# Cross-attention, eight-expert feed-forward routing, and a sixteen-expert attention layer

A Trainium2 kernel in raw Bass, and a series of changes to it. Each change is traced through the code, then its result is given.

Five engine programs run side by side and are ordered only by semaphores; the looped ones start with `C` = 2 extra counts, so that waits of the first trips for work before the start pass. The two attention phases walk `T` = 64 tiles of 128 tokens in software-pipelined steps. Between them an expert phase walks `E0 // 2` = 4 pairs of experts, each pair as `BLOCKS` = 10 blocks of 256 routed rows. There the Sync engine loads weights and rows, the Tensor engine transposes rows into `psT` or `psP`, the Vector engine copies them to `rowsT`, and the Tensor engine forms hidden products in `psS`. The Scalar engine writes the Gelu to `hidT`, the Tensor engine forms output rows in `psR` or `psO`, the Vector engine adds `b2_sb` into `rows_out`, and the Sync engine stores them.

## The inputs

The reference program's inputs, by name, type and shape:

~~~text
x: float32 [128, 64, 128]
ctx_1024: float32 [128, 64, 128]
g_xattn: float32 [2]
g_ffn: float32 [2]
L0_xattn_Wq: float32 [128, 128]
L0_xattn_bq: float32 [128]
L0_xattn_Wk: float32 [128, 128]
L0_xattn_bk: float32 [128]
L0_xattn_Wv: float32 [128, 128]
L0_xattn_bv: float32 [128]
L0_xattn_Wo: float32 [128, 128]
L0_xattn_bo: float32 [128]
L0_ffn_Wr: float32 [128, 8]
L0_ffn_br: float32 [8]
L0_ffn_W1: float32 [8, 128, 512]
L0_ffn_b1: float32 [8, 512]
L0_ffn_W2: float32 [8, 512, 128]
L0_ffn_b2: float32 [8, 128]
L0_ffn_gamma: float32 [128]
L0_ffn_beta: float32 [128]
L0_ffn_token_mask: int32 [4, 256]
L1_ffn_sim_matrix: float32 [128, 16]
L1_ffn_gates: float32 [16]
L1_ffn_q_proj: float32 [16, 128, 128]
L1_ffn_k_proj: float32 [16, 128, 128]
L1_ffn_v_proj: float32 [16, 128, 128]
L1_ffn_o_proj: float32 [16, 128, 128]
~~~

## The kernel

This version passes the check below. Parts that the changes do not touch are left out, as marked.

~~~python
from contextlib import ExitStack
import concourse.bass as bass
from concourse import mybir
ALU = mybir.AluOpType
ACT = mybir.ActivationFunctionType
F32 = mybir.dt.float32
BF16 = mybir.dt.bfloat16
I32 = mybir.dt.int32
U32 = mybir.dt.uint32
AX = mybir.AxisListType
P = 128
B, SEQ, DM = 128, 64, 128
N = B * SEQ
T = N // P
NH = 16
HD = DM // NH
SCALE = float(HD) ** -0.5
G = 4
E0, F0 = 8, 512
FB = F0 // P
CAP = 1280
ROWS = E0 * CAP
XT = CAP // 256
BLOCKS = 2 * XT
E1 = 16
EPS = 1e-5
BAND = 4
NEG = -1.0e30
LOWEST = -3.0e38
SATURATED = 16.635532
E_LAG = 3
RING = 8
SKIP = 1 << 20
W1COL = HD + 1
C = 2
def build(nc, x, ctx_in, g_xattn, g_ffn, Wq, bq, Wk, bk, Wv, bv, Wo, bo, Wr, br, W1, b1, W2, b2,
          gamma, beta, token_mask, sim_matrix, gates, q_proj, k_proj, v_proj, o_proj, out):
    with ExitStack() as stack:
        def sb(name, shape, dt=F32):
            return stack.enter_context(nc.sbuf_tensor(name, shape, dt))
        def sem(name):
            return stack.enter_context(nc.semaphore(name))
# ... lines 43 to 46 left out
        routed = nc.dram_tensor("routed_rows", [ROWS, DM], F32, kind="Internal").ap()
        expert_out = nc.dram_tensor("expert_rows", [ROWS, DM], F32, kind="Internal").ap()
# ... lines 49 to 55 left out
        def part(n, *dims):
            names = "abcd"[:len(dims)]
            size = 1
            for d in dims:
                size *= d
            return arena[:, n * size:(n + 1) * size].rearrange(
                f"p ({' '.join(names)}) -> p {' '.join(names)}", **dict(zip(names, dims)))
# ... lines 63 to 191 left out
        psS = stack.enter_context(nc.psum_tensor("psS", [P, G, 512], F32))
        psT = stack.enter_context(nc.psum_tensor("psT", [P, 512], F32))
        psP = stack.enter_context(nc.psum_tensor("psP", [P, 512], F32))
        psR = stack.enter_context(nc.psum_tensor("psR", [P, 512], F32))
        psO = stack.enter_context(nc.psum_tensor("psO", [P, 512], F32))
# ... lines 197 to 229 left out
        hT_p = sem("hT_p")
        hT_s = sem("hT_s")
        lg_p = sem("lg_p")
        lg_s = sem("lg_s")
        top = sem("top")
        top_kept = sem("top_kept")
        out_s = sem("out_s")
        searched = sem("searched")
        counted = sem("counted")
        simprep = sem("simprep")
        gexp_s = sem("gexp_s")
        routes_d = sem("routes_d")
        zeroed = sem("zeroed")
        staged_s = sem("staged_s")
        put = [sem(f"put{j}") for j in range(RING)]
        taken = sem("taken")
        w_in = [sem(f"w_in{j}") for j in range(2)]
        rows_in_s = [sem(f"rows_in_s{j}") for j in range(2)]
        seen = sem("seen")
        rT_ps = sem("rT_ps")
        rT_sb = sem("rT_sb")
        hid_ps = sem("hid_ps")
        hid_sb = sem("hid_sb")
        yrow_ps = sem("yrow_ps")
        yrow_sb = sem("yrow_sb")
        rows_out_s = [sem(f"rows_out_s{j}") for j in range(2)]
        fetch_idx = sem("fetch_idx")
        fetched_s = [sem(f"fetched_s{j}") for j in range(2)]
        merged = sem("merged")
        moe_n = sem("moe_n")
        squares_s = sem("squares_s")
        norm_s = sem("norm_s")
        x2_s = sem("x2_s")
        vdup_s = [sem(f"vdup_s{j}") for j in range(2)]
        g_in = sem("g_in")
        g_ex = sem("g_ex")
        rw_s = sem("rw_s")
# ... lines 267 to 276 left out
        pr_e = sem("pr_e")
        pr_s = sem("pr_s")
        prT_p = sem("prT_p")
        prT_s = sem("prT_s")
        ao_p = sem("ao_p")
        ao_s = sem("ao_s")
        z_p = sem("z_p")
# ... lines 284 to 286 left out
        LOOPED = [*ctx_s, variances, roots, x_norm, xc_ps, xc_sb, proj, qx_w, kT_w, vx_w, scores, shifted, probs, pT_ps,
                  pT_sb, av, o_norm, oT_p, oT_s, y_p, y_s, h_norm, h_kept, hT_p, hT_s, lg_p, lg_s, top, top_kept,
                  searched, counted, staged_s, taken, *w_in, *rows_in_s, rT_ps, rT_sb, hid_ps, hid_sb, yrow_ps,
                  yrow_sb, *rows_out_s, fetch_idx, merged, moe_n, x2_s, squares_s, norm_s, *vdup_s, g_in, g_ex, rw_s, xs_s, xsT_p, xsT_s,
                  qkv_p, qkv_s, qkT_p, qkT_s, sc_p, sc_m, pr_e, pr_s, prT_p, prT_s, ao_p, ao_s, z_p, z_s, res_s,
                  *res_out]
        def number(k, off):
            return off if k is None else k * 2 + off
        def tile(a, k, off):
            if k is None:
                return a[:, off]
            half = a[:, :, :].rearrange("p (k j) d -> p k j d", j=2)
            return half[:, bass.ds(k + off // 2, 1), off % 2, :].rearrange("p o d -> p (o d)")
        def after(engine, semaphore, count):
            if not isinstance(count, int) or count > 0:
                engine.wait_ge(semaphore, count + C)
        def upto(count, total):
            return min(count, total) if isinstance(count, int) else count
        def run_steps(engine, first, last, before, behind, step):
            lo = -before
            hi = T - 1 - behind
            hi -= (hi - lo + 1) % 2
            for s in range(first, lo):
                step(None, s)
            with engine.Fori(0, (hi - lo + 1) // 2) as k:
                for j in range(2):
                    step(k, lo + j)
            for s in range(hi + 1, last + 1):
                step(None, s)
        def bcast(v, n):
            return v.rearrange("(o n) -> o n", o=1).broadcast_to([P, n])
        LOADS = [
            (wq_sb[:, :], Wq), (wk_sb[:, :], Wk), (wv_sb[:, :], Wv), (wo_sb[:, :], Wo), (wr_sb[:, :], Wr),
# ... lines 320 to 327 left out
        def _(sp):
            for s in LOOPED:
                sp.sem_inc(s, C)
            for dst, src in LOADS:
                sp.dma_start(dst, src).then_inc(loads, 16)
            sp.dma_start(xres[:, 0:4, :], x_d[:, 0:4, :]).then_inc(x_in, 16)
            def load_ctx(k, off):
                i = number(k, off)
                after(sp, xc_ps, i - 1)
                sp.dma_start(ctok[:, off % 2, :], tile(ctx_d, k, off)).then_inc(ctx_s[off % 2], 16)
# ... lines 338 to 340 left out
            sp.dma_start(xres[:, 4:T, :], x_d[:, 4:T, :]).then_inc(x_in, 16)
            with sp.Fori(0, T // 2 - 1) as k:
                for j in range(2):
                    load_ctx(k, 2 + j)
            sp.wait_ge(made, 2)
            for c in range(ROWS // P // 16):
                sp.dma_start(routed.rearrange("(p r) d -> p (r d)", p=P)[:, c * 2048:(c + 1) * 2048], zero1[:, :]).then_inc(zeroed, 16)
            for e3, w in enumerate((q_proj, k_proj, v_proj)):
                sp.dma_start(wqkv[:, :, e3 * DM:(e3 + 1) * DM], w.rearrange("e c h -> c e h")).then_inc(ewts, 16)
            sp.dma_start(wo1[:, :, :], o_proj.rearrange("e h c -> h e c")).then_inc(ewts, 16)
            for s in put:
                sp.wait_ge(s, 32 * T // RING)
            w1_d = W1.rearrange("(k j) c f -> k j c f", j=2)
            w2_d = W2.rearrange("(k j) (f p) c -> k j p f c", j=2, p=P)
            b1_d = b1.rearrange("(k j) (f p) -> k j p f", j=2, p=P)
            b2_d = b2.rearrange("(k j) (o c) -> k j o c", j=2, o=1)
            in_d = routed.rearrange("(k j m r p) d -> k j m p r d", j=2, m=XT, r=2, p=P)
            out_rows_d = expert_out.rearrange("(k j m r p) d -> k j m p r d", j=2, m=XT, r=2, p=P)
            def store_rows(k, t):
                after(sp, yrow_sb, k * BLOCKS + t + 1)
                sp.sem_inc(seen, 1)
                sp.dma_start(out_rows_d[bass.ds(k, 1), t // XT, t % XT].rearrange("o p r d -> (o p) r d"),
                             rows_out[:, t % 2, :, :]).then_inc(rows_out_s[t % 2], 16)
            def load_weights(k, j, done, ahead=0):
                one = bass.ds(k, 1)
                after(sp, yrow_sb, done)
                sp.dma_start(w1_sb[:, j, :], w1_d[ahead:][one, j].rearrange("o c f -> (o c) f")).then_inc(w_in[j], 16)
                sp.dma_start(w2_sb[:, j, :, :], w2_d[ahead:][one, j].rearrange("o p f c -> (o p) f c")).then_inc(w_in[j], 16)
                with nc.allow_non_contiguous_dma(reason="one bias per partition"):
                    sp.dma_start(b1_sb[:, j, :], b1_d[ahead:][one, j].rearrange("o p f -> (o p) f")).then_inc(w_in[j], 16)
                sp.dma_start(b2_sb[:, j, :], b2_d[ahead:][one, j].rearrange("o q c -> (o q) c").broadcast_to([P, DM])).then_inc(w_in[j], 16)
            def load_rows(k, t, ahead=0):
                after(sp, rT_ps, (k * BLOCKS) + (ahead * BLOCKS + t - 1))
                sp.dma_start(rows_in[:, t % 2, :, :], in_d[ahead:][bass.ds(k, 1), t // XT, t % XT].rearrange("o p r d -> (o p) r d")).then_inc(rows_in_s[t % 2], 16)
            def two_experts(k, last):
                for t in range(BLOCKS):
                    if t == 1:
                        load_weights(k, 1, k * BLOCKS)
                    if t == XT + 2 and not last:
                        load_weights(k, 0, k * BLOCKS + XT, ahead=1)
                    if t + 2 < BLOCKS:
                        load_rows(k, t + 2)
                    elif not last:
                        load_rows(k, t + 2 - BLOCKS, ahead=1)
                    if t >= 2:
                        store_rows(k, t - 2)
                for t in range(BLOCKS - 2, BLOCKS):
                    store_rows(k, t)
            load_weights(0, 0, 0)
            for t in range(2):
                load_rows(0, t)
            with sp.Fori(0, E0 // 2 - 1) as k:
                two_experts(k, False)
            two_experts(E0 // 2 - 1, True)
            for s in rows_out_s:
                sp.wait_ge(s, 16 * XT * (E0 // 2) + C)
            def load_ctx2(k, off):
                i = number(k, off)
                after(sp, xc_ps, T + i - 1)
                sp.dma_start(ctok[:, off % 2, :], tile(ctx_d, k, off)).then_inc(ctx_s[off % 2], 16)
                after(sp, vx_w, 2 * T + i * 2 - 2)
                half = ctxdup_d.rearrange("s (k j) b d -> s k j b d", j=2)[:, :, off % 2]
                src = half[:, off // 2] if k is None else half[:, bass.ds(k + off // 2, 1)].rearrange("s o b d -> s (o b) d")
                for h in range(2):
                    sp.dma_start(vdup[h * SEQ:(h + 1) * SEQ, off % 2, :, :], src).then_inc(vdup_s[off % 2], 16)
            def step(k, off):
                if k is not None or 0 <= off + 3 < T:
                    load_ctx2(k, off + 3)
                if k is not None or 0 <= off - 5 < T:
                    after(sp, res_s, number(k, off) - 4)
                    sp.dma_start(tile(out_d, k, off - 5), result[:, (off - 5) % 2, :]).then_inc(res_out[(off - 5) % 2], 16)
            run_steps(sp, -3, T + 4, -5, 3, step)
# ... lines 413 to 415 left out
        def _(pool):
            steps = []
            def make(instruction):
                instruction.then_inc(made, 1)
                steps.append(1)
                pool.wait_ge(made, len(steps))
            make(pool.memset(ones[:, :], 1.0))
            make(pool.memset(zero1[:, :], 0.0))
            make(pool.memset(powr[:, :], -0.5))
            make(pool.affine_select(out=ident[:, :], in_=ones[:, :], pattern=[[-1, P]], compare_op=ALU.is_equal,
                                    fill=0.0, base=0, channel_multiplier=1))
            make(pool.affine_select(out=before[:, :], in_=ones[:, :], pattern=[[1, P]], compare_op=ALU.is_gt,
# ... lines 428 to 460 left out
            with pool.Fori(0, T // RING) as k:
                for j in range(RING):
                    pool.wait_ge(staged_s, k * (2 * RING) + 2 * j + 2 + C)
                    pool.sem_inc(taken, 1)
                    for slot in range(2):
                        pool.indirect_dma_start(
                            out=routed, out_offset=bass.IndirectOffsetOnAxis(ap=staged_row[:, j, slot:slot + 1], axis=0),
                            in_=staged[:, j, :], in_offset=None, bounds_check=ROWS - 1, oob_is_err=False).then_inc(put[j], 16)
            for s in rows_out_s:
                pool.wait_ge(s, 16 * XT * (E0 // 2) + C)
            def fetch(k, off):
                i = number(k, off)
                after(pool, merged, i - 1)
                pool.sem_inc(taken, 1)
                pool.tensor_copy(fetch_row[:, off % 2, :], tile(get_row, k, off)).then_inc(fetch_idx, 1)
                after(pool, fetch_idx, i + 1)
                pool.sem_inc(taken, 1)
                for slot in range(2):
                    pool.indirect_dma_start(
                        out=fetched[:, off % 2, slot, :], out_offset=None, in_=expert_out,
                        in_offset=bass.IndirectOffsetOnAxis(ap=fetch_row[:, off % 2, slot:slot + 1], axis=0)).then_inc(fetched_s[off % 2], 16)
            def step(k, off):
                n = number(k, off)
# ... lines 484 to 506 left out
        MADE = 14
        @block.vector
        def _(dve):
# ... lines 510 to 514 left out
            for b in range(2):
                dve.tensor_copy(headmask[:, b, :, :], headmask4[:, :].unsqueeze(2).broadcast_to([P, 4, SEQ])).then_inc(prep, 1)
            dve.tensor_copy(ident_bf[:, :], ident[:, :]).then_inc(prep, 1)
            dve.tensor_copy(ones_bf[:, :], ones[:, :]).then_inc(prep, 1)
            dve.memset(vx[:, :, :, :, :, :, :], 0.0).then_inc(prep, 1)
# ... lines 520 to 530 left out
            def maxima(i):
                after(dve, scores, i + 1)
                dve.tensor_reduce(mx[:, :].rearrange("p (g a) -> p g a", g=G), s4, AX.X, ALU.max)
            def shift_scores(i, buffer):
                after(dve, pT_ps, 2 * i - 2)
                dve.tensor_tensor(es[:, buffer].rearrange("p g b (a k) -> p g (b a) k", k=SEQ), s4,
                                  mx[:, :].rearrange("p (g a) -> p g a", g=G).unsqueeze(3).broadcast_to([P, G, 4, SEQ]),
                                  ALU.subtract).then_inc(shifted, 1)
            def norm_heads():
                dve.reciprocal(rc[:, :], o_ps[:, :, HD])
                dve.drain()
                dve.tensor_tensor(osb[:, :, :], o_ps[:, :, 0:HD], rc[:, :].unsqueeze(2).broadcast_to([P, NH, HD]),
                                  ALU.mult).then_inc(o_norm, 1)
            def step(k, off):
                n = number(k, off)
                def has(lag):
                    return k is not None or 0 <= off + lag < T
# ... lines 548 to 617 left out
            dve.wait_ge(counted, 1 + C)
            dve.tensor_scalar(simsq[:, :], psT[:, 0:E1], 1e-12, None, ALU.add).then_inc(simprep, 1)
            dve.wait_ge(simprep, 3)
            dve.tensor_tensor(simn[:, :], sim_sb[:, :], simsq[:, :], ALU.mult)
# ... lines 622 to 649 left out
            def count(op, against):
                dve.tensor_tensor(flags[:, :, :], key[:, :, :],
                                  against[:, :].bitcast(F32).unsqueeze(2).broadcast_to([P, E0, T]), op)
                dve.drain()
                with nc.allow_low_precision(reason="counts up to 64 are exact in bfloat16"):
                    dve.tensor_reduce(counts[:, :], flags[:, :, :], AX.X, ALU.add).then_inc(searched, 1)
# ... lines 656 to 685 left out
            def ranks(n):
                dve.wait_ge(counted, 35 + n + C)
                flat = rank[:, :, :].rearrange("p e t -> p (e t)")
                dve.tensor_tensor_scan(flat, restart[:, :, :].rearrange("p e t -> p (e t)"), psR[:, :], 0.0, ALU.mult, ALU.add)
                dve.drain()
                dve.tensor_tensor(flat, flat, psR[:, :], ALU.subtract)
                dve.drain()
                dve.tensor_tensor(flat, flat, psT[:, :], ALU.add)
                dve.drain()
# ... lines 695 to 702 left out
            ranks(1)
            dve.tensor_tensor(rank[:, :, :], rank[:, :, :], caps[:, :].unsqueeze(2).broadcast_to([P, E0, T]), ALU.add)
            dve.wait_ge(gexp_s, 1)
            dve.tensor_scalar(gexp[:, 0, :], gexp[:, 1, :], 1.0, None, ALU.add)
# ... lines 707 to 724 left out
                dve.drain()
            def stage(k, j):
                if k is None:
                    h, r = hres[:, j, :], put_row[:, j, :]
                else:
                    dve.wait_ge(put[j], k * 32)
                    h = hres[:, :, :].rearrange("p (k j) d -> p k j d", j=RING)[:, bass.ds(k, 1), j, :].rearrange("p o d -> p (o d)")
                    r = put_row[:, :, :].rearrange("p (k j) d -> p k j d", j=RING)[:, bass.ds(k, 1), j, :].rearrange("p o d -> p (o d)")
                dve.tensor_copy(staged[:, j, :], h).then_inc(staged_s, 1)
                dve.tensor_copy(staged_row[:, j, :], r).then_inc(staged_s, 1)
            for j in range(RING):
                stage(None, j)
            with dve.Fori(1, T // RING) as k:
                for j in range(RING):
                    stage(k, j)
            yb = (psR, psO)
            tb = (psT, psP)
            def add_bias(k, t):
                n = k * BLOCKS + t
                dve.wait_ge(yrow_ps, n + 1 + C)
                dve.wait_ge(rows_out_s[t % 2], k * (16 * XT) + 16 * (t // 2) + C)
                dve.tensor_tensor(rows_out[:, t % 2, :, :], yb[t % 2][:, 0:2 * P].rearrange("p (r d) -> p r d", r=2),
                                  b2_sb[:, t // XT, :].unsqueeze(1).broadcast_to([P, 2, DM]), ALU.add).then_inc(yrow_sb, 1)
            def keep_turned_rows(k, t):
                n = k * BLOCKS + t
                after(dve, rT_ps, n + 1)
                after(dve, hid_ps, n - 1)
                dve.tensor_copy(rowsT[:, t % 2, :], tb[t % 2][:, 0:2 * P]).then_inc(rT_sb, 1)
            with dve.Fori(0, E0 // 2) as k:
                keep_turned_rows(k, 0)
                for t in range(BLOCKS):
                    if t + 1 < BLOCKS:
                        keep_turned_rows(k, t + 1)
                    if t % XT == 0:
                        dve.wait_ge(w_in[t // XT], k * 64 + 64 + C)
                    if t >= 1:
                        add_bias(k, t - 1)
                add_bias(k, BLOCKS - 1)
            def weigh(k, off):
                i = number(k, off)
                after(dve, xsT_p, i * 4)
                after(dve, h_kept, T + i + 1)
                dve.tensor_tensor(xs[:, :, :], tile(hres, k, off).unsqueeze(1).broadcast_to([P, E1, DM]),
                                  tile(rw, k, off).unsqueeze(2).broadcast_to([P, E1, DM]), ALU.mult).then_inc(xs_s, 1)
            def combine(k, off):
                i = number(k, off)
                rwi = tile(rw, k, off)
                for c in range(4):
                    after(dve, z_p, i * 4 + c + 1)
                    dve.tensor_tensor(z[:, 4 * c:4 * c + 4, :], zb[c % 3][:, :].rearrange("p (e d) -> p e d", e=4),
                                      rwi[:, 4 * c:4 * c + 4].unsqueeze(2).broadcast_to([P, 4, DM]), ALU.mult).then_inc(z_s, 1)
                dve.drain()
                dve.tensor_reduce(zsum[:, :], z[:, :, :].rearrange("p e d -> p d e"), AX.X, ALU.add)
                dve.drain()
                dve.wait_ge(res_out[off % 2], (i - off % 2) * 8 + C)
                dve.scalar_tensor_tensor(result[:, off % 2, :], zsum[:, :], tg[:, 3:4], tile(xres, k, off),
                                         ALU.mult, ALU.add).then_inc(res_s, 1)
            def step(k, off):
                n = number(k, off)
                def has(lag):
                    return k is not None or 0 <= off + lag < T
                m = n - E_LAG
                if has(1 - E_LAG):
# ... lines 788 to 806 left out
                if has(-1 - E_LAG):
# ... lines 808 to 810 left out
                    dve.drain()
                    dve.tensor_reduce(scmax[:, :], sc[:, :], AX.X, ALU.max, negate=True).then_inc(sc_m, 1)
                if has(0):
                    after(dve, av, T + n + 1)
# ... lines 815 to 851 left out
                if has(-1 - E_LAG):
                    after(dve, prT_p, m - 1)
                    dve.tensor_scalar(prn[:, :], pr[:, :], screc[:, 0:1], None, ALU.mult).then_inc(pr_s, 1)
                if has(-1):
                    dve.tensor_scalar(oneh[:, :], iota16[:, :], ixf[:, 0:1], None, ALU.is_equal)
# ... lines 857 to 884 left out
                if has(-E_LAG):
                    after(dve, qkv_p, m + 1)
                    after(dve, ao_p, m - 1)
                    after(dve, qkT_p, m)
                    dve.tensor_copy(qkv[:, (off - E_LAG) % 2, :], psP[:, 0:3 * DM]).then_inc(qkv_s, 1)
                if has(-1 - E_LAG):
                    combine(k, off - E_LAG - 1)
# ... lines 892 to 895 left out
        def _(act):
# ... lines 897 to 900 left out
            def evacuate_probs(i, b):
                after(act, pT_ps, 2 * i + b + 1)
                after(act, av, i)
                act.copy(pT[:, b].rearrange("p g k -> p (g k)"), psR[:, :]).then_inc(pT_sb, 1)
            def exponentials(i, buffer):
                after(act, shifted, i + 1)
                e = es[:, buffer].rearrange("p g b k -> p (g b k)")
                act.activation(e, e, ACT.Exp, scale=SCALE).then_inc(probs, 1)
            def step(k, off):
                n = number(k, off)
                def has(lag):
                    return k is not None or 0 <= off + lag < T
                if has(0):
                    evacuate_probs(n, 0)
# ... lines 915 to 920 left out
                if has(2):
                    after(act, proj, n + 2)
                    act.copy(xT[:, :], psT[:, 0:P]).then_inc(xc_sb, 1)
                    act.copy(cT[:, :, :, :], psT[:, P:2 * P].rearrange("p (b k) -> p b k", b=2).unsqueeze(2)
                             .broadcast_to([P, 2, 2, SEQ])).then_inc(xc_sb, 1)
                if has(-1):
                    after(act, y_p, n - 1)
                    act.copy(oT[:, :], psT[:, 2 * P:3 * P]).then_inc(oT_s, 1)
                if has(-2):
                    after(act, lg_p, n - 2)
                    act.copy(hT[:, :], psT[:, 3 * P:4 * P]).then_inc(hT_s, 1)
                if has(0):
                    evacuate_probs(n, 1)
                if has(1):
                    exponentials(n + 1, (off + 1) % 2)
            run_steps(act, -2, T + 1, -2, 3, step)
            act.wait_ge(routes_d, 1)
            act.activation(gexp[:, 1, :], dist[:, :], ACT.Exp, scale=-1.0).then_inc(gexp_s, 1)
            with act.Fori(0, E0 // 2) as k:
                for t in range(BLOCKS):
                    j = t // XT
                    n = k * BLOCKS + t
                    if t % XT == 0:
                        act.wait_ge(w_in[j], k * 64 + 64 + C)
                    act.wait_ge(hid_ps, n + 1 + C)
                    after(act, yrow_ps, n - 1)
                    for f in range(FB):
                        m = act.activation(hidT[:, t % 2, f, :], psS[:, 2 * (t % 2) + f // 2, (f % 2) * 256:(f % 2) * 256 + 256],
                                           ACT.Gelu, bias=b1_sb[:, j, f:f + 1])
                    m.then_inc(hid_sb, 1)
            def evacuate_shares(i, buffer, c):
                after(act, xsT_p, i * 4 + c + 1)
                after(act, qkv_p, i - 1)
                act.copy(xsT[:, buffer, 4 * c:4 * c + 4, :].rearrange("p e t -> p (e t)"), psS[:, c, :]).then_inc(xsT_s, 1)
            def step(k, off):
                n = number(k, off)
                m = n - E_LAG
                def has(lag):
                    return k is not None or 0 <= off + lag < T
                if has(0):
                    evacuate_probs(T + n, 0)
                if has(2):
                    after(act, xc_ps, T + n + 3)
                if has(-1):
                    after(act, hT_p, T + n)
                if has(2):
                    after(act, scores, T + n + 2)
                    act.copy(kT[:, :], psT[:, 0:P]).then_inc(kT_w, 1)
                    for h in range(4):
                        w = act.activation(qx[:, :, h, :], psT[:, P:2 * P].rearrange("p (b q) -> p b q", b=2), ACT.Copy,
                                           scale=headmask4[:, h:h + 1])
                    w.then_inc(qx_w, 2)
                if has(-1):
                    after(act, lg_p, T + n - 1)
                    act.copy(hT[:, :], psT[:, 3 * P:4 * P]).then_inc(hT_s, 1)
                if has(0):
                    evacuate_probs(T + n, 1)
                if has(1):
                    exponentials(T + n + 1, (off + 1) % 2)
                if has(-1 - E_LAG):
                    after(act, qkT_p, m)
                    act.copy(qkT[:, :], psT[:, 0:2 * P]).then_inc(qkT_s, 1)
                    after(act, sc_m, m)
                    after(act, pr_s, m - 1)
                    act.activation(pr[:, :], sc[:, :], ACT.Exp, bias=scmax[:, 0:1], accum_out=scsum[:, :]).then_inc(pr_e, 1)
                if has(-1):
                    after(act, g_in, n)
                    act.activation(gex[:, :], relu[:, :], ACT.Exp, bias=nomax[:, 0:1]).then_inc(g_ex, 1)
                if has(1 - E_LAG):
                    for c in range(2):
                        evacuate_shares(m + 1, (off + 1 - E_LAG) % 2, c)
                if has(-1 - E_LAG):
                    after(act, prT_p, m)
                    after(act, ao_p, m - 1)
                    act.copy(prT[:, :], psT[:, 3 * P:4 * P]).then_inc(prT_s, 1)
                if has(-1 - E_LAG):
                    after(act, ao_p, m)
                    after(act, z_p, 4 * m - 4)
                    act.copy(aoT[:, :], psT[:, 0:P]).then_inc(ao_s, 1)
                if has(1 - E_LAG):
                    for c in range(2, 4):
# ... lines 1002 to 1012 left out
        def _(pe):
            pe.wait_ge(consts, 1)
            def score_products(start):
                for b in range(2):
                    for hj in range(2):
                        for g in range(G):
                            rows = slice(32 * g, 32 * g + 32)
                            m = pe.matmul(psS[:, g, (2 * b + hj) * SEQ:(2 * b + hj + 1) * SEQ],
                                          qx[rows, b, 2 * hj:2 * hj + 2, :], kT[rows, b * SEQ:(b + 1) * SEQ],
                                          start=start, stop=True, skip_group_check=not start)
                m.then_inc(scores, 1)
            def turn_probs(i, buffer, b):
                after(pe, probs, i + 1)
                after(pe, pT_sb, 2 * i + b)
                for g in range(G):
                    m = pe.transpose(psR[:, g * P:(g + 1) * P], es[:, buffer, g, b, :], ident[:, :])
                m.then_inc(pT_ps, 1)
            def value_products(buffer):
                for b in range(2):
                    for g in range(G):
                        for h in range(2):
                            head = 4 * g + h
                            m = pe.matmul(o_ps[b * SEQ:(b + 1) * SEQ, head:head + 3:2, :],
                                          pT[:, b, g, h * SEQ:(h + 1) * SEQ], vx[:, buffer, b, g, h, :, :],
                                          start=True, stop=True)
                m.then_inc(av, 1)
            def step(k, off):
                n = number(k, off)
                def has(lag):
                    return k is not None or 0 <= off + lag < T
# ... lines 1043 to 1052 left out
                if has(2):
                    after(pe, x_norm, n + 3)
                    pe.transpose(psT[:, 0:P], xn[:, :], ident[:, :])
                    pe.wait_ge(ctx_s[off % 2], (n + 2 - off % 2) * 8 + 16 + C)
                    pe.transpose(psT[:, P:2 * P], ctok[:, off % 2, :], ident[:, :]).then_inc(xc_ps, 1)
                if has(-1):
                    after(pe, o_norm, n)
                    pe.transpose(psT[:, 2 * P:3 * P], osb[:, :, :].rearrange("p h d -> p (h d)"), ident[:, :]).then_inc(oT_p, 1)
                if has(-2):
                    after(pe, h_norm, n - 1)
                    pe.transpose(psT[:, 3 * P:4 * P], hn[:, :], ident[:, :]).then_inc(hT_p, 1)
                if has(0):
                    turn_probs(n, off % 2, 1)
# ... lines 1066 to 1078 left out
                if has(-1):
                    after(pe, oT_s, n)
                    pe.matmul(y_ps, oT[:, :], wo_sb[:, :], start=True, stop=True).then_inc(y_p, 1)
                if has(-2):
                    after(pe, hT_s, n - 1)
                    pe.matmul(psO[:, 400:400 + E0], hT[:, :], wr_sb[:, :], start=True, stop=True).then_inc(lg_p, 1)
                if has(0):
                    after(pe, pT_sb, 2 * n + 2)
# ... lines 1087 to 1089 left out
            pe.wait_ge(simprep, 1)
            pe.matmul(psT[:, 0:E1], ones[:, :], simsq[:, :], start=True, stop=True).then_inc(counted, 1)
            with pe.Fori(0, 32) as n:
                pe.wait_ge(searched, n + 1 + C)
                pe.matmul(psP[:, 0:E0], ones_bf[:, :], counts[:, :], start=True, stop=True).then_inc(counted, 1)
            pe.wait_ge(searched, 33 + C)
            pe.matmul(psP[:, 0:E0], ones_bf[:, :], counts[:, :], start=True, stop=True).then_inc(counted, 1)
            for r in range(2):
                pe.wait_ge(searched, 34 + r + C)
                f = flags[:, :, :].rearrange("p e t -> p (e t)")
                pe.matmul(psT[:, :], before[:, :], f, start=True, stop=True)
                pe.matmul(psR[:, :], ones_bf[:, :], f, start=True, stop=True).then_inc(counted, 1)
            yb = (psR, psO)
            tb = (psT, psP)
            def turn_rows(k, t):
                after(pe, rT_sb, k * BLOCKS + t - 1)
                pe.wait_ge(rows_in_s[t % 2], k * (16 * XT) + 16 * (t // 2) + 16 + C)
                for r in range(2):
                    w = pe.transpose(tb[t % 2][:, r * P:(r + 1) * P], rows_in[:, t % 2, r, :], ident[:, :])
                w.then_inc(rT_ps, 1)
            def hidden_products(k, t):
                n = k * BLOCKS + t
                if t % XT == 0:
                    pe.wait_ge(w_in[t // XT], k * 64 + 64 + C)
                after(pe, rT_sb, n + 1)
                after(pe, hid_sb, n - 1)
                for f in range(FB):
                    w = pe.matmul(psS[:, 2 * (t % 2) + f // 2, (f % 2) * 256:(f % 2) * 256 + 256],
                                  w1_sb[:, t // XT, f * P:(f + 1) * P], rowsT[:, t % 2, :], start=True, stop=True)
                w.then_inc(hid_ps, 1)
            def expert_out_rows(k, t):
                n = k * BLOCKS + t
                after(pe, hid_sb, n + 1)
                after(pe, yrow_sb, n - 1)
                for r in range(2):
                    for f in range(FB):
                        w = pe.matmul(yb[t % 2][:, r * P:(r + 1) * P], hidT[:, t % 2, f, r * P:(r + 1) * P],
                                      w2_sb[:, t // XT, f, :], start=(f == 0), stop=(f == FB - 1))
                w.then_inc(yrow_ps, 1)
            with pe.Fori(0, E0 // 2) as k:
                turn_rows(k, 0)
# ... lines 1131 to 1137 left out
            def turn_shares(i, c):
                for e in range(4 * c, 4 * c + 4):
                    w = pe.transpose(psS[:, c, (e % 4) * P:(e % 4 + 1) * P], xs[:, e, :], ident[:, :])
                w.then_inc(xsT_p, 1)
            def project(i, buffer, c):
                if c == 0:
                    after(pe, qkv_s, i)
                after(pe, xsT_s, i * 4 + c + 1)
                for e in range(4 * c, 4 * c + 4):
                    w = pe.matmul(psP[:, 0:3 * DM], xsT[:, buffer, e, :], wqkv[:, e, :], start=(e == 0), stop=(e == E1 - 1))
                if c == 3:
                    w.then_inc(qkv_p, 1)
            def step(k, off):
# ... lines 1151 to 1154 left out
                def has(lag):
                    return k is not None or 0 <= off + lag < T
# ... lines 1157 to 1171 left out
                if has(2):
                    pe.wait_ge(ctx_s[off % 2], 8 * T + (n + 2 - off % 2) * 8 + 16 + C)
                    pe.transpose(psT[:, 0:P], ctok[:, off % 2, :], ident[:, :])
                    after(pe, x_norm, T + n + 3)
                    pe.transpose(psT[:, P:2 * P], xn[:, :], ident[:, :]).then_inc(xc_ps, 1)
                if has(-1):
                    after(pe, h_norm, T + n)
                    pe.transpose(psT[:, 3 * P:4 * P], hn[:, :], ident[:, :]).then_inc(hT_p, 1)
                if has(-E_LAG):
                    project(m, b, 0)
# ... lines 1182 to 1186 left out
                if has(-1 - E_LAG):
                    after(pe, qkv_s, m)
                    after(pe, prT_s, m - 1)
                    pe.transpose(psT[:, 0:P], qkv[:, o, 0:P], ident[:, :])
                    pe.transpose(psT[:, P:2 * P], qkv[:, o, P:2 * P], ident[:, :]).then_inc(qkT_p, 1)
                if has(-E_LAG):
                    project(m, b, 1)
                if has(-1 - E_LAG):
                    after(pe, qkT_s, m)
                    pe.matmul(psT[:, 2 * P:3 * P], qkT[:, 0:P], qkT[:, P:2 * P], start=True, stop=True).then_inc(sc_p, 1)
                after(pe, o_norm, upto(T + n, 2 * T))
                after(pe, lg_s, upto(T + n - 1, 2 * T))
                if has(-1):
                    pe.matmul(lg_ps, hT[:, :], simn[:, :], start=True, stop=True).then_inc(lg_p, 1)
                if has(0):
                    after(pe, pT_sb, 2 * T + 2 * n + 2)
                    after(pe, vx_w, 2 * T + 2 * n + 2)
                    value_products(off % 2)
                if has(-E_LAG):
                    project(m, b, 2)
                if has(1 - E_LAG):
                    after(pe, shifted, upto(T + n + 2, 2 * T))
                    after(pe, xs_s, m + 2)
                    turn_shares(m + 1, 0)
                    turn_shares(m + 1, 1)
                if has(-1 - E_LAG):
                    after(pe, pr_s, m)
                    pe.transpose(psT[:, 3 * P:4 * P], prn[:, :], ident[:, :]).then_inc(prT_p, 1)
                if has(-E_LAG):
                    project(m, b, 3)
                if has(-1 - E_LAG):
                    after(pe, prT_s, m)
                    pe.matmul(psT[:, 0:P], qkv[:, o, 2 * P:3 * P], prT[:, :], start=True, stop=True).then_inc(ao_p, 1)
                if has(1 - E_LAG):
                    turn_shares(m + 1, 2)
                    turn_shares(m + 1, 3)
                if has(-1 - E_LAG):
                    after(pe, qkv_s, upto(m + 1, T))
                    after(pe, pT_sb, upto(2 * T + 2 * n + 2, 4 * T))
                    after(pe, o_norm, upto(T + n + 1, 2 * T))
                    after(pe, lg_s, upto(T + n, 2 * T))
                    after(pe, ao_s, m)
                    for c in range(4):
                        if c == 3:
                            after(pe, z_s, 4 * m - 3)
                        pe.matmul(zb[c % 3][:, :], aoT[:, :], wo1[:, 4 * c:4 * c + 4, :], start=True, stop=True).then_inc(z_p, 1)
            pe.wait_ge(ewts, 64)
            run_steps(pe, -4, T + 4, -4, 2, step)
_INS = ['x', 'ctx_1024', 'g_xattn', 'g_ffn', 'L0_xattn_Wq', 'L0_xattn_bq', 'L0_xattn_Wk', 'L0_xattn_bk', 'L0_xattn_Wv',
        'L0_xattn_bv', 'L0_xattn_Wo', 'L0_xattn_bo', 'L0_ffn_Wr', 'L0_ffn_br', 'L0_ffn_W1', 'L0_ffn_b1', 'L0_ffn_W2',
        'L0_ffn_b2', 'L0_ffn_gamma', 'L0_ffn_beta', 'L0_ffn_token_mask', 'L1_ffn_sim_matrix', 'L1_ffn_gates',
        'L1_ffn_q_proj', 'L1_ffn_k_proj', 'L1_ffn_v_proj', 'L1_ffn_o_proj']
_OUTS = [((128, 64, 128), 'float32')]
def kernel(**inputs):
    import numpy as _np
    import concourse.bacc as _bacc
    from concourse import mybir as _mybir
    from concourse.bass_utils import run_bass_kernel_spmd as _run
    nc = _bacc.Bacc("TRN2", target_bir_lowering=False, num_devices=1)
    arrays, args = {}, []
    for name in _INS:
        a = _np.ascontiguousarray(inputs[name])
        arrays[f"in_{name}_dram"] = a
        args.append(nc.dram_tensor(f"in_{name}_dram", a.shape, _mybir.dt.from_np(a.dtype), kind="ExternalInput").ap())
    for i, (shape, dtype) in enumerate(_OUTS):
        dt = _mybir.dt.from_np(_np.dtype(dtype))
        args.append(nc.dram_tensor(f"out_{i}_dram", shape, dt, kind="ExternalOutput").ap())
# ... lines 1254 to 1258 left out
~~~

## The check

Each version is built for the chip and then run in the instruction-level simulator with its race detector on. The run must end, and the outputs must be finite and agree with the reference within bounds. A version can fail by a data race (a PSUM bank conflict among them), a semaphore race, a deadlock, NaN or inf, wrong values, a read of memory that it has not written, or a refusal by the build. The simulator fills memory that was never written with NaN and refuses most reads of bytes that still belong to an earlier tile.

## Change 1, to the kernel above

This one passes the check and is taken as given; some later changes start from it.

~~~diff
--- before.py
+++ after.py
@@ -245,7 +245,6 @@
         taken = sem("taken")
         w_in = [sem(f"w_in{j}") for j in range(2)]
         rows_in_s = [sem(f"rows_in_s{j}") for j in range(2)]
-        seen = sem("seen")
         rT_ps = sem("rT_ps")
         rT_sb = sem("rT_sb")
         hid_ps = sem("hid_ps")
@@ -358,12 +357,11 @@
             out_rows_d = expert_out.rearrange("(k j m r p) d -> k j m p r d", j=2, m=XT, r=2, p=P)
             def store_rows(k, t):
                 after(sp, yrow_sb, k * BLOCKS + t + 1)
-                sp.sem_inc(seen, 1)
                 sp.dma_start(out_rows_d[bass.ds(k, 1), t // XT, t % XT].rearrange("o p r d -> (o p) r d"),
                              rows_out[:, t % 2, :, :]).then_inc(rows_out_s[t % 2], 16)
             def load_weights(k, j, done, ahead=0):
                 one = bass.ds(k, 1)
-                after(sp, yrow_sb, done)
+                after(sp, yrow_ps, done)
                 sp.dma_start(w1_sb[:, j, :], w1_d[ahead:][one, j].rearrange("o c f -> (o c) f")).then_inc(w_in[j], 16)
                 sp.dma_start(w2_sb[:, j, :, :], w2_d[ahead:][one, j].rearrange("o p f c -> (o p) f c")).then_inc(w_in[j], 16)
                 with nc.allow_non_contiguous_dma(reason="one bias per partition"):
@@ -376,15 +374,12 @@
                 for t in range(BLOCKS):
                     if t == 1:
                         load_weights(k, 1, k * BLOCKS)
-                    if t == XT + 2 and not last:
+                    if t == XT + 1 and not last:
                         load_weights(k, 0, k * BLOCKS + XT, ahead=1)
                     if t + 2 < BLOCKS:
                         load_rows(k, t + 2)
                     elif not last:
                         load_rows(k, t + 2 - BLOCKS, ahead=1)
-                    if t >= 2:
-                        store_rows(k, t - 2)
-                for t in range(BLOCKS - 2, BLOCKS):
                     store_rows(k, t)
             load_weights(0, 0, 0)
             for t in range(2):
~~~

## Change 2, on top of change 1

~~~diff
--- before.py
+++ after.py
@@ -932,13 +932,16 @@
             act.wait_ge(routes_d, 1)
             act.activation(gexp[:, 1, :], dist[:, :], ACT.Exp, scale=-1.0).then_inc(gexp_s, 1)
             with act.Fori(0, E0 // 2) as k:
-                for t in range(BLOCKS):
+                for t in range(2 * XT):
                     j = t // XT
-                    n = k * BLOCKS + t
+                    n = k * (2 * XT) + t
                     if t % XT == 0:
                         act.wait_ge(w_in[j], k * 64 + 64 + C)
                     act.wait_ge(hid_ps, n + 1 + C)
-                    after(act, yrow_ps, n - 1)
+                    if t >= 2:
+                        act.wait_ge(yrow_ps, n - 1 + C)
+                    else:
+                        act.wait_ge(yrow_ps, k * (2 * XT) + C)
                     for f in range(FB):
                         m = act.activation(hidT[:, t % 2, f, :], psS[:, 2 * (t % 2) + f // 2, (f % 2) * 256:(f % 2) * 256 + 256],
                                            ACT.Gelu, bias=b1_sb[:, j, f:f + 1])
~~~

The change writes the Scalar engine's expert loop with `2 * XT` and splits its `yrow_ps` wait, using `n - 1 + C` from `t = 2` on and `k * (2 * XT) + C` for the first two blocks. Two things are to be checked: whether `hidT[:, t % 2]` is fully read by `expert_out_rows` before it is rewritten, and whether the Tensor engine can reach each awaited `yrow_ps` count without that block's `hid_sb`.

`expert_out_rows` reads `hidT[:, t % 2]` and increments `yrow_ps` once per block, so a rewrite at block n needs n - 1 counts, which end with block n - 2. From `t = 2` on the wait is `n - 1 + C`, the value that `after` gave for a symbolic `n`. At `t = 1`, `k * (2 * XT)` = 10k is again n - 1. At `t = 0`, 10k is n, one count more than needed. Each rewrite therefore follows the reads of its slot.

Only `t = 0` asks for more, namely all ten blocks of the preceding pair. The line ahead of it has awaited `hid_ps` for block 10k. `hidden_products(k, 0)` awaits `rT_sb` at 10k + 1, and the Vector engine reaches that count in `keep_turned_rows(k, 0)`, behind the preceding pair's `add_bias(k, BLOCKS - 1)`. That call awaited `yrow_ps` at 10k. The count is thus present before block 10k's Gelu, without its `hid_sb`. In pair 0 the wait is `C`, which the Sync engine adds at the start.

Verdict: it passes the check.

Result: the version passed the check.

## Change 3, to the kernel above

~~~diff
--- before.py
+++ after.py
@@ -363,7 +363,7 @@
                              rows_out[:, t % 2, :, :]).then_inc(rows_out_s[t % 2], 16)
             def load_weights(k, j, done, ahead=0):
                 one = bass.ds(k, 1)
-                after(sp, yrow_sb, done)
+                after(sp, yrow_ps, done)
                 sp.dma_start(w1_sb[:, j, :], w1_d[ahead:][one, j].rearrange("o c f -> (o c) f")).then_inc(w_in[j], 16)
                 sp.dma_start(w2_sb[:, j, :, :], w2_d[ahead:][one, j].rearrange("o p f c -> (o p) f c")).then_inc(w_in[j], 16)
                 with nc.allow_non_contiguous_dma(reason="one bias per partition"):
@@ -376,7 +376,7 @@
                 for t in range(BLOCKS):
                     if t == 1:
                         load_weights(k, 1, k * BLOCKS)
-                    if t == XT + 2 and not last:
+                    if t == XT + 1 and not last:
                         load_weights(k, 0, k * BLOCKS + XT, ahead=1)
                     if t + 2 < BLOCKS:
                         load_rows(k, t + 2)
~~~

The change makes `load_weights` wait on `yrow_ps` instead of `yrow_sb` and moves the prefetch of the next pair's first weights from `t == XT + 2` to `t == XT + 1`. Two things are to be checked: whether reads of `w1_sb`, `w2_sb` and `b1_sb` are over when `yrow_ps` reaches `done`, and whether every `add_bias` read of `b2_sb[:, j, :]` ends before its reload.

`expert_out_rows` awaits `hid_sb` at n + 1, so the Scalar engine's Gelu of that block has read `b1_sb` and the products with `w1_sb` are over. Its last matmul over `w2_sb` carries the `yrow_ps` increment, and the Trainium skill's page "TensorE: Matmul & The Clock Gate" states that matmuls complete in program order. At `done`, the reads of these three buffers have ended.

`b2_sb` is read one stage later, in `add_bias`, which starts only once `yrow_ps` holds n + 1 and then increments `yrow_sb`. At `t == XT + 1` = 6, `load_weights(k, 0, k * BLOCKS + XT, ahead=1)` awaits `yrow_ps` at 10k + 5, so the matmuls of block 4 are done. The Sync engine's latest store is `store_rows(k, 3)`, from iteration 5, which awaited `yrow_sb` at 10k + 4. That covers `add_bias` of blocks 0 to 3. `add_bias(k, 4)` reads `b2_sb[:, 0, :]` after the same `yrow_ps` count that releases the reload, and nothing orders the two. The DMA can put the next pair's bias under that read.

Verdict: it fails with a data race.

Result: the version failed with a data race.

~~~text
RaceCondition: Single-core race (core 0)
WRITE(b2_sb) without proper synchronization with prior op READ(b2_sb) which is DVE instruction #1783, but this WRITE is only synchronized with DVE instructions through #1781. The current op is SDMA packets on HWDGE queue of SP (qSPDynamicHW) engines 0,1,2,3,4,5,6,7,8,9,10,11,12,13,14,15 (#112 on engine 0).
Prior Instruction I-1977 : DVE TensorTensor wait:S[rows_out_s0]>=R[DVE_tmp_1974] out=[dt.float32@rows_out_set:[[512, 128], [1, 256]]] in=[dt.float32@psR_set:[[512, 128], [1, 256]], dt.float32@b2_sb_set:[[256, 128], [0, 2], [1, 128]]] op=AluOpType.add  update:S[yrow_sb]++1
[cut]
~~~

## Change 4, on top of change 1

~~~diff
--- before.py
+++ after.py
@@ -1210,12 +1210,14 @@
                 if has(-E_LAG):
                     project(m, b, 3)
                 if has(-1 - E_LAG):
-                    after(pe, prT_s, m)
-                    pe.matmul(psT[:, 0:P], qkv[:, o, 2 * P:3 * P], prT[:, :], start=True, stop=True).then_inc(ao_p, 1)
+                    after(pe, pr_s, m)
+                    pe.transpose(psT[:, 3 * P:4 * P], prn[:, :], ident[:, :]).then_inc(prT_p, 1)
                 if has(1 - E_LAG):
                     turn_shares(m + 1, 2)
                     turn_shares(m + 1, 3)
                 if has(-1 - E_LAG):
+                    after(pe, prT_s, m)
+                    pe.matmul(psT[:, 0:P], qkv[:, o, 2 * P:3 * P], prT[:, :], start=True, stop=True).then_inc(ao_p, 1)
                     after(pe, qkv_s, upto(m + 1, T))
                     after(pe, pT_sb, upto(2 * T + 2 * n + 2, 4 * T))
                     after(pe, o_norm, upto(T + n + 1, 2 * T))
~~~

The change issues the `prn` transpose, with its `pr_s` wait and `prT_p` increment, after `project(m, b, 3)` as well as before it, and moves the `ao_p` product behind `turn_shares`. Two things are to be checked: whether the `prT_p` counts awaited elsewhere match each write of `psT[:, 3 * P:4 * P]`, and whether the moved product leaves no cycle among `prT_s`, `ao_p` and `xsT_p`.

`prT_p` is now incremented twice per tile: by the transpose ahead of `project(m, b, 3)` and by the added one behind it. Both write `psT[:, 3 * P:4 * P]`. The Scalar engine awaits `after(act, prT_p, m)` and copies that range to `prT`. For tile 0, m is 1, so the first transpose alone satisfies the wait. The four matmuls of `project(m, b, 3)` follow, and then the second transpose, whose only wait, `pr_s` at m, has already passed. Nothing orders it against the Scalar engine's copy of `psT`.

`psT` is one 2 KiB bank, and the Trainium skill's page "PSUM — Partial Sum Buffer" gives a write and a read by two engines in one bank and quadrant as a collision that can corrupt the read. From tile 1 on there is a second fault: the wait for m = 2 is met by tile 0's two increments, so the copy can precede tile 1's transpose. Tile 0 comes first.

The moved product closes no cycle: `turn_shares` contains no wait, so `xsT_p` advances before the Tensor engine awaits `prT_s`.

Verdict: it fails with a data race.

Result: the version failed with a data race.

~~~text
PsumBankConflict: PSUM bank conflict (core 0): Activation READ(psT) and the earlier PE WRITE(psT) both use PSUM bank 4, partitions 0-31, and nothing orders them: the earlier instruction is PE instruction #4137 and engine Activation is only synchronized with PE instructions through #4132. Two engines may not access one 2048-byte PSUM bank within the same 32-partition quadrant at the same time, reads included and whether or not their bytes overlap (here partitions 0-127 on PE and 0-127 on Activation): the bank is one single-ported RAM per partition and the hardware does not arbitrate. On trn2 the NEFF runs to completion and NRT reports TRAINIUM_NC_ERROR_TYPE_PSUM_COLLISION (NRT_EXEC_COMPLETED_WITH_ERR, code 1004), a colliding read can return corrupted data and a colliding Activation or DVE write is mostly dropped; measured for every pairing of a PE write, an Activation read or write and a DVE read or write in one block, clean across quadrants and across banks. Order the two with a semaphore wait, or put them on different banks. (neuron-cc's scheduler fences such pairs, in a pass concourse does not run; Tile serializes the accesses to each PSUM bank.)
[cut]
~~~
